# Reworked start-up and drain of the hand-synchronised two-layer conv kernel: partial mixing for the first two images, double-buffered routing weights, reordered prologue and tail

A Trainium2 kernel in raw Bass, reviewed for correctness before it was run.

## The reference

~~~python
import numpy as np
import jax
import jax.numpy as jnp
def _softmax(x, axis=-1):
    return jax.nn.softmax(x, axis=axis)
def _gelu(x):
    return jax.nn.gelu(x, approximate=True)
def _silu(x):
    return jax.nn.silu(x)
def _sigmoid(x):
    return jax.nn.sigmoid(x)
def _layernorm(x, axis=-1, eps=1e-05):
    m = jnp.mean(x, axis=axis, keepdims=True)
    v = jnp.var(x, axis=axis, keepdims=True)
    return (x - m) / jnp.sqrt(v + eps)
def _scatter_add(tgt, idx, src, axis=0):
    return tgt.at[idx].add(src)
def _segment_sum(src, seg, n):
    return jax.ops.segment_sum(src, seg, n)
kernel_name = 'mk_conv_preact_d2_conv_nchw256_r2_5adcac'
def setup_inputs(seed: int=0):
    np.random.seed(seed)
    _w = jnp.asarray
    def _rec_inputs():
        import jax
        import jax.numpy as jnp
        _gk = jax.random.key(seed)
        x = -0.0003929 + 0.9999 * jax.random.normal(jax.random.fold_in(_gk, 1), (16, 128, 32, 32), jnp.float32)
        return x
    x = _rec_inputs()
    def _L0_conv_setup():
        import jax, jax.numpy as jnp
        import numpy as np
        from jax import lax
        BN_EPS = 1e-05
        key = jax.random.key(seed)
        ks = jax.random.split(key, 4)
        B, C1, H, W = (16, 128, 32, 32)
        E, C2, K = (4, 128, 3)
        x = jax.random.normal(ks[0], (B, C1, H, W), dtype=jnp.float32)
        w_route = jax.random.normal(ks[1], (E, C1), dtype=jnp.float32) * 0.02
        b_route = jnp.zeros((E,), dtype=jnp.float32)
        w_experts = jax.random.normal(ks[2], (E, C2, C1, K, K), dtype=jnp.float32) * 0.02
        bn_gamma = jnp.ones((C2,), dtype=jnp.float32)
        bn_beta = jnp.zeros((C2,), dtype=jnp.float32)
        bn_mean = jnp.zeros((C2,), dtype=jnp.float32)
        bn_var = jnp.ones((C2,), dtype=jnp.float32)
        return {'x': x, 'w_route': w_route, 'b_route': b_route, 'w_experts': w_experts, 'bn_gamma': bn_gamma, 'bn_beta': bn_beta, 'bn_mean': bn_mean, 'bn_var': bn_var}
    _L0_conv_all = _L0_conv_setup()
    _L0_conv_in = {k: v for k, v in _L0_conv_all.items() if k in ('w_route', 'b_route', 'w_experts', 'bn_gamma', 'bn_beta', 'bn_mean', 'bn_var')}
    del _L0_conv_all
    def _L1_conv_setup():
        import jax, jax.numpy as jnp
        import numpy as np
        key = jax.random.key(seed)
        kx, kw = jax.random.split(key)
        x = jax.random.normal(kx, (32, 128, 56, 56), dtype=jnp.float32)
        W = jax.random.normal(kw, (128, 128, 3, 3), dtype=jnp.float32)
        return {'x': x, 'W': W}
    _L1_conv_all = _L1_conv_setup()
    _L1_conv_in = {k: v for k, v in _L1_conv_all.items() if k in ('W',)}
    del _L1_conv_all
    return {'x': x, 'L0_conv_w_route': _L0_conv_in['w_route'], 'L0_conv_b_route': _L0_conv_in['b_route'], 'L0_conv_w_experts': _L0_conv_in['w_experts'], 'L0_conv_bn_gamma': _L0_conv_in['bn_gamma'], 'L0_conv_bn_beta': _L0_conv_in['bn_beta'], 'L0_conv_bn_mean': _L0_conv_in['bn_mean'], 'L0_conv_bn_var': _L0_conv_in['bn_var'], 'L1_conv_W': _L1_conv_in['W']}
def reference(x, L0_conv_w_route, L0_conv_b_route, L0_conv_w_experts, L0_conv_bn_gamma, L0_conv_bn_beta, L0_conv_bn_mean, L0_conv_bn_var, L1_conv_W):
    import jax
    import jax.numpy as jnp
    def _L0_conv_ref(x, w_route, b_route, w_experts, bn_gamma, bn_beta, bn_mean, bn_var):
        import jax, jax.numpy as jnp
        import numpy as np
        from jax import lax
        BN_EPS = 1e-05
        pooled = jnp.mean(x, axis=(2, 3))
        routing = jax.nn.sigmoid(pooled @ w_route.T + b_route)
        E, Co, Ci, kh, kw = w_experts.shape
        w = w_experts.reshape(E * Co, Ci, kh, kw)
        pad = kh // 2
        y = lax.conv_general_dilated(x, w, window_strides=(1, 1), padding=[(pad, pad), (pad, pad)], dimension_numbers=('NCHW', 'OIHW', 'NCHW'))
        B, _, Ho, Wo = y.shape
        y = y.reshape(B, E, Co, Ho, Wo)
        out = jnp.einsum('beohw,be->bohw', y, routing)
        inv = bn_gamma / jnp.sqrt(bn_var + BN_EPS)
        out = out * inv[None, :, None, None] + (bn_beta - bn_mean * inv)[None, :, None, None]
        return jax.nn.silu(out)
    def _L1_conv_ref(x, W):
        import jax, jax.numpy as jnp
        import numpy as np
        Wb = jnp.sign(W)
        out = jax.lax.conv_general_dilated(x, Wb, window_strides=(1, 1), padding=((1, 1), (1, 1)), rhs_dilation=(1, 1), dimension_numbers=('NCHW', 'OIHW', 'NCHW'), feature_group_count=1)
        return out
    def _gn(v, G=32, eps=1e-05):
        B_, C_, H_, W_ = v.shape
        g = v.reshape(B_, G, C_ // G, H_, W_)
        m = jnp.mean(g, axis=(2, 3, 4), keepdims=True)
        s = jnp.var(g, axis=(2, 3, 4), keepdims=True)
        return ((g - m) / jnp.sqrt(s + eps)).reshape(v.shape)
    def _ln_c(v, eps=1e-06):
        m = jnp.mean(v, axis=1, keepdims=True)
        s = jnp.var(v, axis=1, keepdims=True)
        return (v - m) / jnp.sqrt(s + eps)
    def _ln_t(v, eps=1e-05):
        m = jnp.mean(v, axis=-1, keepdims=True)
        s = jnp.var(v, axis=-1, keepdims=True)
        return (v - m) / jnp.sqrt(s + eps)
    def _to_tokens(v):
        B_, C_, H_, W_ = v.shape
        return v.reshape(B_, C_, H_ * W_).transpose(0, 2, 1)
    def _from_tokens(t, like):
        B_, C_, H_, W_ = like.shape
        return t.transpose(0, 2, 1).reshape(B_, C_, H_, W_)
    x = x + _L0_conv_ref(_gn(x), L0_conv_w_route, L0_conv_b_route, L0_conv_w_experts, L0_conv_bn_gamma, L0_conv_bn_beta, L0_conv_bn_mean, L0_conv_bn_var)
    x = x + _L1_conv_ref(_gn(x), L1_conv_W)
    return x
_drawn_inputs = setup_inputs
def setup_inputs(seed=0):
    import zlib
    import numpy as np
    out = dict(_drawn_inputs(seed))
    spreads = {'L0_conv_b_route': (0.0, 0.381),
     'L0_conv_bn_gamma': (1.0, 0.2),
     'L0_conv_bn_beta': (0.0, 0.1),
     'L0_conv_bn_mean': (0.0, 0.1),
     'L0_conv_bn_var': (1.0, 0.2)}
    factors = {'L0_conv_w_route': 52.774}
    for name, (base, spread) in spreads.items():
        noise = np.random.default_rng([zlib.crc32(name.encode()), seed]).standard_normal(out[name].shape)
        drawn = base * np.exp(spread * noise) if base else spread * noise
        out[name] = jnp.asarray(drawn.astype(out[name].dtype))
    for name, factor in factors.items():
        out[name] = (out[name] * factor).astype(out[name].dtype)
    return out
~~~

## The kernel before

This version passed the check below.

~~~python
from contextlib import ExitStack
import numpy as np
import concourse.bass as bass
from concourse import mybir
F32 = mybir.dt.float32
F16 = mybir.dt.float16
ALU = mybir.AluOpType
ACT = mybir.ActivationFunctionType
AX_X = mybir.AxisListType.X
B, C, H, W = 16, 128, 32, 32
E, K = 4, 3
HW = H * W
GROUPS = 32
GSIZE = C // GROUPS
PH, PW = H + 2, W + 2
TILES = H // 2
NU = 4
KCO = K * C
BANK = 512
GN_EPS = 1e-5
BN_EPS = 1e-5
ACT_SCALE = 256.0
MORDER = (1, 2, 0, 3)
IN, MID = 0, 1
SQ = 32
SG = SQ // GSIZE
WARM = 10
P_GAMMA, P_BETA, P_MEAN, P_VAR, P_WROUTE, P_BROUTE, P_COLS = 0, 1, 2, 3, 4, 8, 12
def build(nc, x, w_experts, w_sign, params, out):
    x_v = x.rearrange("b c h w -> b c (h w)")
    out_v = out.rearrange("b c h w -> b c (h w)")
    we_v = w_experts.rearrange("p k e x o -> p k e (x o)")
    ws_v = w_sign.rearrange("p y x o -> p (y x o)")
    with ExitStack() as ctx:
        def sb(name, shape, dt=F32):
            return ctx.enter_context(nc.sbuf_tensor(name, shape, dt))
        def psum(name, shape):
            return ctx.enter_context(nc.psum_tensor(name, shape, F32))
        def sem(name):
            return ctx.enter_context(nc.semaphore(name))
        X = sb("X", [C, B * HW])
        UE = sb("UE", [C, E, NU, KCO])
        g1 = sb("g1", [C, E, KCO])
        gsum = sb("gsum", [C, E, KCO])
        U = [sb(f"U{p}", [C, NU, KCO]) for p in range(2)]
        xn = sb("xn", [C, PH, PW])
        V = [sb(f"V{p}", [C, NU, TILES, PW]) for p in range(2)]
        m1s = sb("m1s", [C, BANK])
        m12 = sb("m12", [C, 2, BANK])
        y = sb("y", [C, H, W])
        hn = sb("hn", [C, HW])
        hi = [sb(f"hi{p}", [C, PH, PW], F16) for p in range(2)]
        lo = [sb(f"lo{p}", [C, PH, PW], F16) for p in range(2)]
        ws_raw = sb("ws_raw", [C, K * KCO])
        ws_pos = sb("ws_pos", [C, K * KCO], F16)
        ws_neg = sb("ws_neg", [C, K * KCO], F16)
        ws = sb("ws", [C, K * KCO], F16)
        prm = sb("prm", [C, P_COLS])
        ones = sb("ones", [C, C])
        nhalf = sb("nhalf", [C, 2])
        bn_ve = sb("bn_ve", [C, 1])
        bn_rs = sb("bn_rs", [C, 1])
        bn_scale = sb("bn_scale", [C, 1])
        bn_mscale = sb("bn_mscale", [C, 1])
        bn_shift = sb("bn_shift", [C, 1])
        stat = sb("stat", [C, 2 * SQ])
        nmean = sb("nmean", [C, 2])
        statT = sb("statT", [C, 2 * SQ])
        gsumT = sb("gsumT", [C, SG])
        dev2T = sb("dev2T", [C, SQ])
        spreadT = sb("spreadT", [C, SQ])
        gspreadT = sb("gspreadT", [C, SG])
        normT = sb("normT", [C, 3 * SQ])
        norm = sb("norm", [C, 3 * SQ])
        rstd = sb("rstd", [C, 2])
        gbias = sb("gbias", [C, 2])
        mean, var = stat[:, 0:2], stat[:, SQ:SQ + 2]
        ve, ngmean, dev_in = norm[:, 0:2], norm[:, SQ:SQ + 2], norm[:, 2 * SQ + IN:2 * SQ + IN + 1]
        contrib = sb("contrib", [C, E])
        pooled = sb("pooled", [C, E])
        bshare = sb("bshare", [C, E])
        wroute = sb("wroute", [C, E])
        junk = sb("junk", [C, HW])
        th = sb("th", [C, E])
        warm_out = sb("warm_out", [C, 1])
        hsum = sb("hsum", [C, 1])
        route = sb("route", [C, E])
        pm = [psum(f"pm{k}", [C, BANK]) for k in range(NU)]
        pc = psum("pc", [C, 2, BANK])
        ps_route = psum("ps_route", [C, BANK])
        ps_warm = psum("ps_warm", [C, BANK])
        ps_logits = ps_route[:, 0:E]
        x_loaded = [sem("x_loaded0"), sem("x_loaded1")]
        we_loaded = [sem(f"we_loaded{e}") for e in range(E)]
        ws_loaded = sem("ws_loaded")
        prm_loaded = sem("prm_loaded")
        stored = sem("stored")
        zeroed = sem("zeroed")
        bn_ve_ready = sem("bn_ve_ready")
        bn_rs_ready = sem("bn_rs_ready")
        bn_ready = sem("bn_ready")
        g1_halved = sem("g1_halved")
        gsum_ready = sem("gsum_ready")
        ue_ready = sem("ue_ready")
        ws_ready = sem("ws_ready")
        mean_in_ready = sem("mean_in_ready")
        mean_mid_ready = sem("mean_mid_ready")
        nmean_in_ready = sem("nmean_in_ready")
        nmean_mid_ready = sem("nmean_mid_ready")
        var_in_ready = sem("var_in_ready")
        var_mid_ready = sem("var_mid_ready")
        statT_ready = sem("statT_ready")
        gsumT_ready = sem("gsumT_ready")
        dev2T_ready = sem("dev2T_ready")
        spreadT_ready = sem("spreadT_ready")
        gspreadT_ready = sem("gspreadT_ready")
        normT_ready = sem("normT_ready")
        norm_ready = sem("norm_ready")
        rstd_ready = sem("rstd_ready")
        gbias_ready = sem("gbias_ready")
        contrib_ready = sem("contrib_ready")
        pooled_ready = sem("pooled_ready")
        plogits_ready = sem("plogits_ready")
        route_prm_ready = sem("route_prm_ready")
        tanh_ready = sem("tanh_ready")
        route_ready = sem("route_ready")
        xn_ready = sem("xn_ready")
        v_ready = sem("v_ready")
        mix_first = sem("mix_first")
        mixed = sem("mixed")
        m_ready = sem("m_ready")
        m1_copied = sem("m1_copied")
        m12_ready = sem("m12_ready")
        y_ready = sem("y_ready")
        silu_ready = sem("silu_ready")
        h_ready = sem("h_ready")
        hn_ready = sem("hn_ready")
        hi_ready = sem("hi_ready")
        lo_ready = sem("lo_ready")
        conv_ready = sem("conv_ready")
        out_ready = sem("out_ready")
        def img(i):
            return X[:, bass.ts(i, HW)]
        def has(i):
            return not isinstance(i, int) or 0 <= i < B
        def wait(eng, s, n):
            if not isinstance(n, int) or n > 0:
                eng.wait_ge(s, n)
        def at(i, n):
            return isinstance(i, int) and i == n
        def apart(eng):
            eng.wait_ge(prm_loaded, 16)
        def chained(t):
            return has(t + 2) or has(t)
        def mixed_by(i):
            return (E - 1) * (i + 1) + (NU - 1) * (E - 1)
        def pipeline(eng, step):
            lo_t, hi_t = 2, B - 2
            for t in range(-2, lo_t):
                step(t, t % 2)
            with eng.Fori(lo_t, hi_t - 1, 2) as t:
                step(t, 0)
                step(t + 1, 1)
            for t in range(hi_t, B + 2):
                step(t, t % 2)
        block = ctx.enter_context(nc.Block())
        @block.sync
        def _(sp):
            def load(i, p):
                sp.dma_start(img(i), x_v[i, :, :]).then_inc(x_loaded[p], 16)
            load(0, 0)
            sp.dma_start(prm[:], params).then_inc(prm_loaded, 16)
            for e in range(E):
                sp.dma_start(UE[:, e, 0, :], we_v[:, 0, e, :]).then_inc(we_loaded[e], 16)
                sp.dma_start(UE[:, e, NU - 1, :], we_v[:, 2, e, :]).then_inc(we_loaded[e], 16)
                sp.dma_start(g1[:, e, :], we_v[:, 1, e, :]).then_inc(we_loaded[e], 16)
                if e == 1:
                    load(1, 1)
            sp.dma_start(ws_raw[:], ws_v).then_inc(ws_loaded, 16)
            with sp.Fori(2, B - 1, 2) as i:
                for p in range(2):
                    sp.wait_ge(x_loaded[p], i * 8)
                    load(i + p, p)
            with sp.Fori(0, B - 1) as i:
                sp.wait_ge(out_ready, i + 1)
                sp.dma_start(out_v[i, :, :], img(i)).then_inc(stored, 16)
            for half in range(2):
                sp.wait_ge(out_ready, B + half)
                cols = slice(half * BANK, (half + 1) * BANK)
                sp.dma_start(out_v[B - 1, :, cols], img(B - 1)[:, cols]).then_inc(stored, 16)
            sp.wait_ge(stored, 16 * (B + 1))
        @block.gpsimd
        def _(pool):
            nc.gpsimd.memset(nhalf[:], -0.5).then_inc(zeroed, 1)
            nc.gpsimd.memset(ones[:], 1.0).then_inc(zeroed, 1)
            for buf in (xn, *hi, *lo):
                nc.gpsimd.memset(buf[:, 0:PH:PH - 1, :], 0.0).then_inc(zeroed, 1)
                nc.gpsimd.memset(buf[:, 1:PH - 1, 0:PW:PW - 1], 0.0).then_inc(zeroed, 1)
            nc.gpsimd.memset(stat[:], 0.0).then_inc(zeroed, 1)
            for p in range(2):
                nc.gpsimd.memset(V[p][:].rearrange("p k t w -> p (k t) w")[:, :, 0:PW:PW - 1], 0.0).then_inc(zeroed, 1)
            pool.wait_ge(zeroed, 1)
            pool.wait_ge(bn_ve_ready, 1)
            nc.gpsimd.tensor_tensor(bn_rs[:], bn_ve[:], nhalf[:, 0:1], ALU.pow).then_inc(bn_rs_ready, 1)
            def expert(e):
                pool.wait_ge(we_loaded[e], 48)
                nc.gpsimd.tensor_tensor(gsum[:, e, :], UE[:, e, 0, :], UE[:, e, NU - 1, :], ALU.add) \
                  .then_inc(gsum_ready, 1)
            def sign_weights():
                pool.wait_ge(ws_loaded, 16)
                nc.gpsimd.tensor_scalar(ws_pos[:], ws_raw[:], 0.0, None, ALU.is_gt).then_inc(ws_ready, 1)
                nc.gpsimd.tensor_scalar(ws_neg[:], ws_raw[:], 0.0, None, ALU.is_lt).then_inc(ws_ready, 1)
                pool.wait_ge(ws_ready, 2)
                nc.gpsimd.tensor_tensor(ws[:], ws_pos[:], ws_neg[:], ALU.subtract).then_inc(ws_ready, 1)
            def step(t, p):
                if at(t, -2):
                    expert(0)
                    expert(1)
                if at(t, -1):
                    expert(2)
                    expert(3)
                if at(t, 0):
                    sign_weights()
                if chained(t):
                    pool.wait_ge(norm_ready, t + 3)
                    nc.gpsimd.tensor_tensor(rstd[:], ve, nhalf[:], ALU.pow).then_inc(rstd_ready, 1)
            pipeline(pool, step)
        @block.tensor
        def _(pe):
            def warm():
                for n in range(WARM):
                    nc.tensor.matmul(ps_warm[:, 0:C], ones[:], ones[:], start=True, stop=True)
            def route_logits(i):
                if has(i):
                    pe.wait_ge(pooled_ready, i + 1)
                    nc.tensor.matmul(ps_logits, ones[:], pooled[:], start=True, stop=True) \
                      .then_inc(plogits_ready, 1)
            def condconv_row(t, p, n):
                if not has(t):
                    return
                k = MORDER[n]
                pe.wait_ge(v_ready, NU * t + n + 1)
                if at(t, 0):
                    pe.wait_ge(mixed, (E - 1) * (n + 1))
                elif n == 0:
                    pe.wait_ge(mixed, mixed_by(t))
                if k == 1:
                    wait(pe, m1_copied, t)
                elif k == 2:
                    wait(pe, m12_ready, 2 * t)
                else:
                    wait(pe, y_ready, 2 * t - (1 if k == 0 else 0))
                for kx in range(K):
                    mm = nc.tensor.matmul(pm[k][:], U[p][:, k, kx * C:(kx + 1) * C],
                                          V[p][:, k, :, kx:kx + W], start=(kx == 0), stop=(kx == K - 1))
                mm.then_inc(m_ready, 1)
            def sign_conv(i, p, n):
                part, half, tap = n // (2 * K * K), n // (K * K) % 2, n % (K * K)
                ky, kx = tap // K, tap % K
                if n == 0:
                    pe.wait_ge(hi_ready, i + 1)
                    wait(pe, out_ready, i)
                if n == 2 * K * K:
                    pe.wait_ge(lo_ready, i + 1)
                r = half * (H // 2) + ky
                mm = nc.tensor.matmul(pc[:, half, :], ws[:, tap * C:(tap + 1) * C],
                                      (hi, lo)[part][p][:, r:r + H // 2, kx:kx + W],
                                      start=(part == 0 and tap == 0), stop=(part == 1 and tap == K * K - 1))
                if part == 1 and tap == K * K - 1:
                    mm.then_inc(conv_ready, 1)
            def step(t, p):
                if at(t, -2) or at(t, -1):
                    route_logits(t + 1)
                    if at(t, -1):
                        warm()
                    return
                condconv_row(t, p, 0)
                route_logits(t + 1)
                for n in range(1, NU):
                    condconv_row(t, p, n)
                if at(t, 1):
                    pe.wait_ge(ws_ready, 3)
                if has(t - 1):
                    for n in range(4 * K * K):
                        sign_conv(t - 1, 1 - p, n)
            pe.wait_ge(zeroed, 2)
            pe.wait_ge(prm_loaded, 16)
            pipeline(pe, step)
        @block.scalar
        def _(act):
            def stats_in(i, p):
                if has(i):
                    apart(act)
                    act.wait_ge(x_loaded[p], 16 * (i // 2 + 1) if isinstance(i, int) else 8 * (i - p) + 16)
                    wait(act, statT_ready, i)
                    nc.scalar.activation(junk[:], img(i), ACT.Identity, scale=1.0 / HW,
                                         accum_out=mean[:, IN:IN + 1]).then_inc(mean_in_ready, 1)
                    act.wait_ge(mean_in_ready, i + 1)
                    channel_var(i, IN, nmean_in_ready, var_in_ready)
            def stats_mid(i):
                if has(i):
                    act.wait_ge(mean_mid_ready, i + 1)
                    act.wait_ge(statT_ready, i + 2)
                    channel_var(i, MID, nmean_mid_ready, var_mid_ready)
            def channel_var(i, col, nmean_ready, var_ready):
                c = slice(col, col + 1)
                nc.scalar.activation(nmean[:, c], mean[:, c], ACT.Copy, scale=-HW ** -0.5).then_inc(nmean_ready, 1)
                apart(act)
                act.wait_ge(nmean_ready, i + 1)
                nc.scalar.activation(junk[:], img(i), ACT.Square, bias=nmean[:, c], scale=HW ** -0.5,
                                     accum_out=var[:, c]).then_inc(var_ready, 1)
            def normalise(i):
                if has(i):
                    apart(act)
                    act.wait_ge(gbias_ready, i + 1)
                    nc.scalar.activation(xn[:, 1:1 + H, 1:1 + W],
                                         img(i).rearrange("p (h w) -> p h w", h=H), ACT.Identity,
                                         bias=gbias[:, IN:IN + 1], scale=rstd[:, IN:IN + 1]).then_inc(xn_ready, 1)
            def routing(i):
                if has(i):
                    act.wait_ge(plogits_ready, i + 1)
                    nc.scalar.activation(th[:], ps_logits, ACT.Tanh, scale=0.5).then_inc(tanh_ready, 1)
                    act.wait_ge(tanh_ready, i + 1)
                    if not at(i, 0):
                        act.wait_ge(mixed, mixed_by(i - 1))
                    nc.scalar.activation(route[:], th[:], ACT.Copy, bias=0.5, scale=0.5).then_inc(route_ready, 1)
            def mix(i, p):
                if has(i):
                    act.wait_ge(route_ready, i + 1)
                    if at(i, 0):
                        act.wait_ge(ue_ready, 2)
                    wait(act, m_ready, NU * (i - 1))
                    nc.scalar.activation(U[p][:].rearrange("p k n -> p (k n)"),
                                         UE[:, 0, :, :].rearrange("p k n -> p (k n)"), ACT.Copy,
                                         scale=route[:, 0:1]).then_inc(mix_first, 1)
            def split(i, p):
                if has(i):
                    apart(act)
                    act.wait_ge(gbias_ready, i + 3)
                    nc.scalar.activation(hi[p][:, 1:1 + H, 1:1 + W],
                                         img(i).rearrange("p (h w) -> p h w", h=H), ACT.Identity,
                                         bias=gbias[:, MID:MID + 1], scale=rstd[:, MID:MID + 1]).then_inc(hi_ready, 1)
                    nc.scalar.activation(hn[:], img(i), ACT.Identity, bias=gbias[:, MID:MID + 1],
                                         scale=rstd[:, MID:MID + 1]).then_inc(hn_ready, 1)
            def halve_g1(e):
                act.wait_ge(we_loaded[e], 48)
                nc.scalar.mul(g1[:, e, :], g1[:, e, :], 0.5).then_inc(g1_halved, 1)
            def copy_m1(i):
                if has(i):
                    act.wait_ge(m_ready, NU * i + 1)
                    wait(act, m12_ready, 2 * i)
                    nc.scalar.copy(m1s[:], pm[1][:]).then_inc(m1_copied, 1)
            def silu(i):
                if has(i):
                    act.wait_ge(y_ready, 2 * i + 2)
                    nc.scalar.activation(y[:], y[:], ACT.Silu, bias=bn_shift[:, 0:1],
                                         scale=bn_scale[:, 0:1]).then_inc(silu_ready, 1)
            def step(t, p):
                if at(t, -1):
                    halve_g1(0)
                    halve_g1(1)
                normalise(t + 1)
                if at(t, -1):
                    halve_g1(2)
                routing(t + 1)
                mix(t + 1, 1 - p)
                if at(t, -1):
                    halve_g1(3)
                copy_m1(t)
                split(t - 1, 1 - p)
                stats_in(t + 2, p)
                if at(t, 0):
                    act.wait_ge(bn_ready, 4)
                silu(t)
                stats_mid(t)
            act.wait_ge(zeroed, 1)
            nc.scalar.activation(warm_out[:], nhalf[:, 0:1], ACT.Silu)
            act.wait_ge(zeroed, 15)
            pipeline(act, step)
        @block.vector
        def _(dve):
            v = nc.vector
            def chain_start(t):
                if not chained(t):
                    return
                n = t + 3
                groups = lambda ap: ap.rearrange("p (g k) -> p g k", k=GSIZE)
                spread_out = lambda ap: ap[:].unsqueeze(2).to_broadcast([C, SG, GSIZE])
                devT = normT[:, 2 * SQ:3 * SQ]
                if has(t + 2):
                    dve.wait_ge(var_in_ready, t + 3)
                if has(t):
                    dve.wait_ge(mean_mid_ready, t + 1)
                    dve.wait_ge(var_mid_ready, t + 1)
                v.transpose(statT[:], stat[:]).then_inc(statT_ready, 1)
                dve.wait_ge(statT_ready, n)
                v.tensor_reduce(gsumT[:], groups(statT[:, 0:SQ]), AX_X, ALU.add).then_inc(gsumT_ready, 1)
                dve.wait_ge(gsumT_ready, n)
                v.scalar_tensor_tensor(out=groups(devT), in0=spread_out(gsumT), scalar=-1.0 / GSIZE,
                                       in1=groups(statT[:, 0:SQ]), op0=ALU.mult, op1=ALU.add) \
                 .then_inc(normT_ready, 1)
                v.tensor_scalar(groups(normT[:, SQ:2 * SQ]), spread_out(gsumT), -1.0 / GSIZE, None, ALU.mult) \
                 .then_inc(normT_ready, 1)
                dve.wait_ge(normT_ready, 3 * n - 2)
                v.tensor_tensor(dev2T[:], devT, devT, ALU.mult).then_inc(dev2T_ready, 1)
                dve.wait_ge(dev2T_ready, n)
                v.tensor_tensor(spreadT[:], dev2T[:], statT[:, SQ:2 * SQ], ALU.add).then_inc(spreadT_ready, 1)
                dve.wait_ge(spreadT_ready, n)
                v.tensor_reduce(gspreadT[:], groups(spreadT[:]), AX_X, ALU.add).then_inc(gspreadT_ready, 1)
                dve.wait_ge(gspreadT_ready, n)
                v.tensor_scalar(groups(normT[:, 0:SQ]), spread_out(gspreadT), 1.0 / (GSIZE * ACT_SCALE ** 2),
                                GN_EPS / ACT_SCALE ** 2, ALU.mult, ALU.add).then_inc(normT_ready, 1)
                dve.wait_ge(normT_ready, 3 * n)
                v.transpose(norm[:], normT[:]).then_inc(norm_ready, 1)
            def chain_end(t):
                if not chained(t):
                    return
                dve.wait_ge(rstd_ready, t + 3)
                v.tensor_tensor(gbias[:], ngmean, rstd[:], ALU.mult).then_inc(gbias_ready, 1)
                if has(t + 2):
                    v.tensor_scalar(contrib[:], wroute[:], dev_in, rstd[:, IN:IN + 1], ALU.mult, ALU.mult) \
                     .then_inc(contrib_ready, 1)
                    dve.wait_ge(contrib_ready, t + 3)
                    v.tensor_tensor(pooled[:], contrib[:], bshare[:], ALU.add).then_inc(pooled_ready, 1)
            def expert(e):
                dve.wait_ge(gsum_ready, e + 1)
                dve.wait_ge(g1_halved, e + 1)
                for k, op in ((1, ALU.add), (2, ALU.subtract)):
                    v.scalar_tensor_tensor(out=UE[:, e, k, :], in0=gsum[:, e, :], scalar=0.5, in1=g1[:, e, :],
                                           op0=ALU.mult, op1=op).then_inc(ue_ready, 1)
            def transform(i, p, k):
                if not has(i):
                    return
                if k == MORDER[0]:
                    dve.wait_ge(xn_ready, i + 1)
                    wait(dve, m_ready, NU * (i - 1))
                a, b, op = ((0, 2, ALU.subtract), (1, 2, ALU.add), (2, 1, ALU.subtract), (1, 3, ALU.subtract))[k]
                v.tensor_tensor(V[p][:, k, :, 1:1 + W], xn[:, a:a + H - 1:2, 1:1 + W],
                                xn[:, b:b + H - 1:2, 1:1 + W], op).then_inc(v_ready, 1)
            def mix_first_image(n):
                k = MORDER[n]
                dve.wait_ge(mix_first, 1)
                dve.wait_ge(ue_ready, 2 * E)
                for e in range(1, E):
                    if e > 1:
                        dve.wait_ge(mixed, (E - 1) * n + e - 1)
                    v.scalar_tensor_tensor(out=U[0][:, k, :], in0=UE[:, e, k, :], scalar=route[:, e:e + 1],
                                           in1=U[0][:, k, :], op0=ALU.mult, op1=ALU.add).then_inc(mixed, 1)
            def mix(i, p, e):
                if has(i):
                    if e == 1:
                        dve.wait_ge(mix_first, i + 1)
                    else:
                        dve.wait_ge(mixed, mixed_by(i) - E + e)
                    u = U[p][:].rearrange("p k n -> p (k n)")
                    v.scalar_tensor_tensor(out=u, in0=UE[:, e, :, :].rearrange("p k n -> p (k n)"),
                                           scalar=route[:, e:e + 1], in1=u, op0=ALU.mult, op1=ALU.add) \
                     .then_inc(mixed, 1)
            def low_part(i, p):
                if has(i):
                    dve.wait_ge(hn_ready, i + 1)
                    dve.wait_ge(hi_ready, i + 1)
                    wait(dve, conv_ready, 2 * i - 2)
                    v.tensor_tensor(lo[p][:, 1:1 + H, 1:1 + W], hn[:].rearrange("p (h w) -> p h w", h=H),
                                    hi[p][:, 1:1 + H, 1:1 + W], ALU.subtract).then_inc(lo_ready, 1)
            def inverse(i, part):
                if not has(i):
                    return
                rows = y[:].rearrange("p (t two) w -> p two t w", two=2)
                view = lambda ap: ap.rearrange("p (t w) -> p t w", t=TILES)
                if part == 0:
                    dve.wait_ge(m1_copied, i + 1)
                    dve.wait_ge(m_ready, NU * i + 2)
                    wait(dve, y_ready, 2 * i)
                    v.tensor_tensor(m12[:, 0, :], m1s[:], pm[2][:], ALU.add).then_inc(m12_ready, 1)
                    v.tensor_tensor(m12[:, 1, :], m1s[:], pm[2][:], ALU.subtract).then_inc(m12_ready, 1)
                elif part == 1:
                    dve.wait_ge(m12_ready, 2 * i + 1)
                    dve.wait_ge(m_ready, NU * i + 3)
                    v.tensor_tensor(rows[:, 0, :, :], view(m12[:, 0, :]), view(pm[0][:]), ALU.add).then_inc(y_ready, 1)
                else:
                    dve.wait_ge(m12_ready, 2 * i + 2)
                    dve.wait_ge(m_ready, NU * i + 4)
                    v.tensor_tensor(rows[:, 1, :, :], view(m12[:, 1, :]), view(pm[3][:]), ALU.subtract) \
                     .then_inc(y_ready, 1)
            def residual(i):
                if has(i):
                    dve.wait_ge(silu_ready, i + 1)
                    v.scalar_tensor_tensor(out=img(i), in0=y[:].rearrange("p h w -> p (h w)"), scalar=1.0, in1=img(i),
                                           op0=ALU.mult, op1=ALU.add, accum_out=hsum[:]).then_inc(h_ready, 1)
                    dve.wait_ge(h_ready, i + 1)
                    v.tensor_scalar(mean[:, MID:MID + 1], hsum[:], 1.0 / HW, None, ALU.mult).then_inc(mean_mid_ready, 1)
            def output(i):
                if has(i):
                    dve.wait_ge(conv_ready, 2 * i + 2)
                    v.scalar_tensor_tensor(out=img(i), in0=pc[:].rearrange("p a n -> p (a n)"),
                                           scalar=1.0 / ACT_SCALE, in1=img(i), op0=ALU.mult, op1=ALU.add) \
                     .then_inc(out_ready, 1)
            def output_last():
                for half in range(2):
                    dve.wait_ge(conv_ready, 2 * B - 1 + half)
                    part = img(B - 1)[:, half * BANK:(half + 1) * BANK]
                    v.scalar_tensor_tensor(out=part, in0=pc[:, half, :], scalar=1.0 / ACT_SCALE, in1=part,
                                           op0=ALU.mult, op1=ALU.add).then_inc(out_ready, 1)
            def step(t, p):
                if at(t, B + 1):
                    output_last()
                    return
                output(t - 2)
                if not at(t, 0):
                    chain_end(t - 1)
                if at(t, -1):
                    expert(1)
                for k in MORDER:
                    transform(t + 1, 1 - p, k)
                if at(t, -1):
                    expert(2)
                    expert(3)
                    mix_first_image(0)
                    chain_start(-1)
                    mix_first_image(1)
                    chain_end(-1)
                    mix_first_image(2)
                    mix_first_image(3)
                    return
                mix(t + 1, 1 - p, 1)
                inverse(t, 0)
                inverse(t, 1)
                mix(t + 1, 1 - p, 2)
                inverse(t, 2)
                low_part(t - 1, 1 - p)
                residual(t)
                mix(t + 1, 1 - p, 3)
                chain_start(t)
                if at(t, -2):
                    expert(0)
            dve.wait_ge(prm_loaded, 16)
            v.tensor_scalar(bn_ve[:], prm[:, P_VAR:P_VAR + 1], BN_EPS, None, ALU.add).then_inc(bn_ve_ready, 1)
            v.tensor_scalar(bshare[:], prm[:, P_BROUTE:P_BROUTE + E], 1.0 / C, None, ALU.mult) \
             .then_inc(route_prm_ready, 1)
            v.tensor_scalar(wroute[:], prm[:, P_WROUTE:P_WROUTE + E], 1.0 / ACT_SCALE, None, ALU.mult) \
             .then_inc(route_prm_ready, 1)
            dve.wait_ge(bn_rs_ready, 1)
            v.tensor_tensor(bn_scale[:], bn_rs[:], prm[:, P_GAMMA:P_GAMMA + 1], ALU.mult).then_inc(bn_ready, 1)
            dve.wait_ge(bn_ready, 1)
            v.tensor_tensor(bn_mscale[:], bn_scale[:], prm[:, P_MEAN:P_MEAN + 1], ALU.mult).then_inc(bn_ready, 1)
            dve.wait_ge(bn_ready, 2)
            v.tensor_tensor(bn_shift[:], prm[:, P_BETA:P_BETA + 1], bn_mscale[:], ALU.subtract).then_inc(bn_ready, 1)
            v.tensor_scalar(bn_scale[:], bn_scale[:], 1.0 / ACT_SCALE, None, ALU.mult).then_inc(bn_ready, 1)
            dve.wait_ge(route_prm_ready, 2)
            dve.wait_ge(zeroed, 15)
            pipeline(dve, step)
def kernel(x, L0_conv_w_route, L0_conv_b_route, L0_conv_w_experts, L0_conv_bn_gamma, L0_conv_bn_beta,
           L0_conv_bn_mean, L0_conv_bn_var, L1_conv_W):
    import concourse.bacc as bacc
    from concourse.bass_utils import run_bass_kernel_spmd
    lay = np.ascontiguousarray
    bn = [np.asarray(a)[:, None] for a in (L0_conv_bn_gamma, L0_conv_bn_beta, L0_conv_bn_mean, L0_conv_bn_var)]
    params = bn + [np.asarray(L0_conv_w_route).T, np.broadcast_to(np.asarray(L0_conv_b_route)[None, :], (C, E))]
    arrays = {
        "x": lay(x),
        "w_experts": lay(np.transpose(np.asarray(L0_conv_w_experts), (2, 3, 0, 4, 1))),
        "w_sign": lay(np.transpose(np.asarray(L1_conv_W), (1, 2, 3, 0))),
        "params": lay(np.concatenate(params, axis=1)),
    }
    nc = bacc.Bacc("TRN2", target_bir_lowering=False, num_devices=1)
    args = [nc.dram_tensor(n, a.shape, mybir.dt.from_np(a.dtype), kind="ExternalInput").ap() for n, a in arrays.items()]
    out = nc.dram_tensor("out", (B, C, H, W), F32, kind="ExternalOutput").ap()
    build(nc, *args, out)
    r = run_bass_kernel_spmd(nc, [arrays], core_ids=[0])
    return r.results[0]["out"]
~~~

## The change

The change shortens the pipeline's fill and drain. Expert kernels for images 0 and 1 are mixed in three parts, so TensorE can start its first products before the whole mix is done. Routing weights get one buffer per image parity, so ScalarE can prepare the next image's weights earlier. The first VectorE steps become explicit schedules, warm-up matmuls are split around the first routing product, and the last full step computes its normalisation bias before the previous output.

~~~diff
--- before.py
+++ after.py
@@ -20,12 +20,14 @@
 GN_EPS = 1e-5
 BN_EPS = 1e-5
 ACT_SCALE = 256.0
 MORDER = (1, 2, 0, 3)
+MIX_PARTS = ((slice(1, 2), slice(2, 3), slice(0, NU, 3)), (slice(1, 2), slice(2, 3), slice(0, NU, 3)))
+MIX_PART_OF = (0, 1, 2, 2)
 IN, MID = 0, 1
 SQ = 32
 SG = SQ // GSIZE
-WARM = 10
+WARM = (6, 14)
 P_GAMMA, P_BETA, P_MEAN, P_VAR, P_WROUTE, P_BROUTE, P_COLS = 0, 1, 2, 3, 4, 8, 12
 def build(nc, x, w_experts, w_sign, params, out):
     x_v = x.rearrange("b c h w -> b c (h w)")
     out_v = out.rearrange("b c h w -> b c (h w)")
@@ -83,9 +85,9 @@
         junk = sb("junk", [C, HW])
         th = sb("th", [C, E])
         warm_out = sb("warm_out", [C, 1])
         hsum = sb("hsum", [C, 1])
-        route = sb("route", [C, E])
+        route = [sb(f"route{p}", [C, E]) for p in range(2)]
         pm = [psum(f"pm{k}", [C, BANK]) for k in range(NU)]
         pc = psum("pc", [C, 2, BANK])
         ps_route = psum("ps_route", [C, BANK])
         ps_warm = psum("ps_warm", [C, BANK])
@@ -151,10 +153,14 @@
         def apart(eng):
             eng.wait_ge(prm_loaded, 16)
         def chained(t):
             return has(t + 2) or has(t)
+        def parts_before(i):
+            if isinstance(i, int):
+                return sum(len(MIX_PARTS[j]) if j < len(MIX_PARTS) else 1 for j in range(i))
+            return i + sum(len(parts) - 1 for parts in MIX_PARTS)
         def mixed_by(i):
-            return (E - 1) * (i + 1) + (NU - 1) * (E - 1)
+            return (E - 1) * parts_before(i + 1)
         def pipeline(eng, step):
             lo_t, hi_t = 2, B - 2
             for t in range(-2, lo_t):
                 step(t, t % 2)
@@ -173,10 +179,9 @@
             for e in range(E):
                 sp.dma_start(UE[:, e, 0, :], we_v[:, 0, e, :]).then_inc(we_loaded[e], 16)
                 sp.dma_start(UE[:, e, NU - 1, :], we_v[:, 2, e, :]).then_inc(we_loaded[e], 16)
                 sp.dma_start(g1[:, e, :], we_v[:, 1, e, :]).then_inc(we_loaded[e], 16)
-                if e == 1:
-                    load(1, 1)
+            load(1, 1)
             sp.dma_start(ws_raw[:], ws_v).then_inc(ws_loaded, 16)
             with sp.Fori(2, B - 1, 2) as i:
                 for p in range(2):
                     sp.wait_ge(x_loaded[p], i * 8)
@@ -226,10 +231,10 @@
                     nc.gpsimd.tensor_tensor(rstd[:], ve, nhalf[:], ALU.pow).then_inc(rstd_ready, 1)
             pipeline(pool, step)
         @block.tensor
         def _(pe):
-            def warm():
-                for n in range(WARM):
+            def warm(products):
+                for n in range(products):
                     nc.tensor.matmul(ps_warm[:, 0:C], ones[:], ones[:], start=True, stop=True)
             def route_logits(i):
                 if has(i):
                     pe.wait_ge(pooled_ready, i + 1)
@@ -239,10 +244,10 @@
                 if not has(t):
                     return
                 k = MORDER[n]
                 pe.wait_ge(v_ready, NU * t + n + 1)
-                if at(t, 0):
-                    pe.wait_ge(mixed, (E - 1) * (n + 1))
+                if isinstance(t, int) and t < len(MIX_PARTS):
+                    pe.wait_ge(mixed, (E - 1) * (parts_before(t) + MIX_PART_OF[n] + 1))
                 elif n == 0:
                     pe.wait_ge(mixed, mixed_by(t))
                 if k == 1:
                     wait(pe, m1_copied, t)
@@ -269,16 +274,18 @@
                 if part == 1 and tap == K * K - 1:
                     mm.then_inc(conv_ready, 1)
             def step(t, p):
                 if at(t, -2) or at(t, -1):
+                    if at(t, -1):
+                        warm(WARM[0])
                     route_logits(t + 1)
                     if at(t, -1):
-                        warm()
+                        warm(WARM[1])
                     return
-                condconv_row(t, p, 0)
-                route_logits(t + 1)
-                for n in range(1, NU):
+                for n in range(NU):
                     condconv_row(t, p, n)
+                    if n == (1 if at(t, 0) else 0):
+                        route_logits(t + 1)
                 if at(t, 1):
                     pe.wait_ge(ws_ready, 3)
                 if has(t - 1):
                     for n in range(4 * K * K):
@@ -315,25 +322,29 @@
                     act.wait_ge(gbias_ready, i + 1)
                     nc.scalar.activation(xn[:, 1:1 + H, 1:1 + W],
                                          img(i).rearrange("p (h w) -> p h w", h=H), ACT.Identity,
                                          bias=gbias[:, IN:IN + 1], scale=rstd[:, IN:IN + 1]).then_inc(xn_ready, 1)
-            def routing(i):
+            def routing(i, p):
                 if has(i):
                     act.wait_ge(plogits_ready, i + 1)
                     nc.scalar.activation(th[:], ps_logits, ACT.Tanh, scale=0.5).then_inc(tanh_ready, 1)
                     act.wait_ge(tanh_ready, i + 1)
-                    if not at(i, 0):
-                        act.wait_ge(mixed, mixed_by(i - 1))
-                    nc.scalar.activation(route[:], th[:], ACT.Copy, bias=0.5, scale=0.5).then_inc(route_ready, 1)
+                    if not isinstance(i, int) or i >= 2:
+                        act.wait_ge(mixed, mixed_by(i - 2))
+                    nc.scalar.activation(route[p][:], th[:], ACT.Copy, bias=0.5, scale=0.5).then_inc(route_ready, 1)
             def mix(i, p):
                 if has(i):
                     act.wait_ge(route_ready, i + 1)
                     if at(i, 0):
                         act.wait_ge(ue_ready, 2)
+                        for rows in MIX_PARTS[0]:
+                            nc.scalar.activation(U[p][:, rows, :], UE[:, 0, rows, :], ACT.Copy,
+                                                 scale=route[p][:, 0:1]).then_inc(mix_first, 1)
+                        return
                     wait(act, m_ready, NU * (i - 1))
                     nc.scalar.activation(U[p][:].rearrange("p k n -> p (k n)"),
                                          UE[:, 0, :, :].rearrange("p k n -> p (k n)"), ACT.Copy,
-                                         scale=route[:, 0:1]).then_inc(mix_first, 1)
+                                         scale=route[p][:, 0:1]).then_inc(mix_first, 1)
             def split(i, p):
                 if has(i):
                     apart(act)
                     act.wait_ge(gbias_ready, i + 3)
@@ -356,18 +367,19 @@
                     nc.scalar.activation(y[:], y[:], ACT.Silu, bias=bn_shift[:, 0:1],
                                          scale=bn_scale[:, 0:1]).then_inc(silu_ready, 1)
             def step(t, p):
                 if at(t, -1):
-                    halve_g1(0)
-                    halve_g1(1)
+                    for e in range(E - 1):
+                        halve_g1(e)
+                if at(t, 0):
+                    copy_m1(t)
                 normalise(t + 1)
                 if at(t, -1):
-                    halve_g1(2)
-                routing(t + 1)
+                    halve_g1(E - 1)
+                routing(t + 1, 1 - p)
                 mix(t + 1, 1 - p)
-                if at(t, -1):
-                    halve_g1(3)
-                copy_m1(t)
+                if not at(t, 0):
+                    copy_m1(t)
                 split(t - 1, 1 - p)
                 stats_in(t + 2, p)
                 if at(t, 0):
                     act.wait_ge(bn_ready, 4)
@@ -421,14 +433,14 @@
                     v.tensor_scalar(contrib[:], wroute[:], dev_in, rstd[:, IN:IN + 1], ALU.mult, ALU.mult) \
                      .then_inc(contrib_ready, 1)
                     dve.wait_ge(contrib_ready, t + 3)
                     v.tensor_tensor(pooled[:], contrib[:], bshare[:], ALU.add).then_inc(pooled_ready, 1)
-            def expert(e):
-                dve.wait_ge(gsum_ready, e + 1)
-                dve.wait_ge(g1_halved, e + 1)
-                for k, op in ((1, ALU.add), (2, ALU.subtract)):
-                    v.scalar_tensor_tensor(out=UE[:, e, k, :], in0=gsum[:, e, :], scalar=0.5, in1=g1[:, e, :],
-                                           op0=ALU.mult, op1=op).then_inc(ue_ready, 1)
+            def expert(e, k):
+                if k == 1:
+                    dve.wait_ge(gsum_ready, e + 1)
+                    dve.wait_ge(g1_halved, e + 1)
+                v.scalar_tensor_tensor(out=UE[:, e, k, :], in0=gsum[:, e, :], scalar=0.5, in1=g1[:, e, :],
+                                       op0=ALU.mult, op1=ALU.add if k == 1 else ALU.subtract).then_inc(ue_ready, 1)
             def transform(i, p, k):
                 if not has(i):
                     return
                 if k == MORDER[0]:
@@ -436,26 +448,26 @@
                     wait(dve, m_ready, NU * (i - 1))
                 a, b, op = ((0, 2, ALU.subtract), (1, 2, ALU.add), (2, 1, ALU.subtract), (1, 3, ALU.subtract))[k]
                 v.tensor_tensor(V[p][:, k, :, 1:1 + W], xn[:, a:a + H - 1:2, 1:1 + W],
                                 xn[:, b:b + H - 1:2, 1:1 + W], op).then_inc(v_ready, 1)
-            def mix_first_image(n):
-                k = MORDER[n]
-                dve.wait_ge(mix_first, 1)
-                dve.wait_ge(ue_ready, 2 * E)
+            def mix_part(i, n):
+                rows = MIX_PARTS[i][n]
+                dve.wait_ge(mix_first, n + 1 if i == 0 else len(MIX_PARTS[0]) + i)
+                dve.wait_ge(ue_ready, 2 * E - (1 if i == 0 and n == 0 else 0))
                 for e in range(1, E):
                     if e > 1:
-                        dve.wait_ge(mixed, (E - 1) * n + e - 1)
-                    v.scalar_tensor_tensor(out=U[0][:, k, :], in0=UE[:, e, k, :], scalar=route[:, e:e + 1],
-                                           in1=U[0][:, k, :], op0=ALU.mult, op1=ALU.add).then_inc(mixed, 1)
+                        dve.wait_ge(mixed, (E - 1) * (parts_before(i) + n) + e - 1)
+                    v.scalar_tensor_tensor(out=U[i][:, rows, :], in0=UE[:, e, rows, :], scalar=route[i][:, e:e + 1],
+                                           in1=U[i][:, rows, :], op0=ALU.mult, op1=ALU.add).then_inc(mixed, 1)
             def mix(i, p, e):
                 if has(i):
                     if e == 1:
-                        dve.wait_ge(mix_first, i + 1)
+                        dve.wait_ge(mix_first, i + len(MIX_PARTS[0]))
                     else:
                         dve.wait_ge(mixed, mixed_by(i) - E + e)
                     u = U[p][:].rearrange("p k n -> p (k n)")
                     v.scalar_tensor_tensor(out=u, in0=UE[:, e, :, :].rearrange("p k n -> p (k n)"),
-                                           scalar=route[:, e:e + 1], in1=u, op0=ALU.mult, op1=ALU.add) \
+                                           scalar=route[p][:, e:e + 1], in1=u, op0=ALU.mult, op1=ALU.add) \
                      .then_inc(mixed, 1)
             def low_part(i, p):
                 if has(i):
                     dve.wait_ge(hn_ready, i + 1)
@@ -505,36 +517,64 @@
             def step(t, p):
                 if at(t, B + 1):
                     output_last()
                     return
-                output(t - 2)
-                if not at(t, 0):
-                    chain_end(t - 1)
-                if at(t, -1):
-                    expert(1)
-                for k in MORDER:
-                    transform(t + 1, 1 - p, k)
-                if at(t, -1):
-                    expert(2)
-                    expert(3)
-                    mix_first_image(0)
-                    chain_start(-1)
-                    mix_first_image(1)
-                    chain_end(-1)
-                    mix_first_image(2)
-                    mix_first_image(3)
-                    return
-                mix(t + 1, 1 - p, 1)
-                inverse(t, 0)
-                inverse(t, 1)
-                mix(t + 1, 1 - p, 2)
-                inverse(t, 2)
-                low_part(t - 1, 1 - p)
-                residual(t)
-                mix(t + 1, 1 - p, 3)
-                chain_start(t)
                 if at(t, -2):
-                    expert(0)
+                    chain_start(t)
+                    for k in (1, 2):
+                        expert(0, k)
+                elif at(t, -1):
+                    first_kernels()
+                elif at(t, 0):
+                    first_image()
+                else:
+                    if at(t, B):
+                        chain_end(t - 1)
+                        output(t - 2)
+                    else:
+                        output(t - 2)
+                        chain_end(t - 1)
+                    for k in MORDER:
+                        transform(t + 1, 1 - p, k)
+                    mix(t + 1, 1 - p, 1)
+                    inverse(t, 0)
+                    inverse(t, 1)
+                    mix(t + 1, 1 - p, 2)
+                    inverse(t, 2)
+                    low_part(t - 1, 1 - p)
+                    residual(t)
+                    mix(t + 1, 1 - p, 3)
+                    chain_start(t)
+            def first_kernels():
+                chain_end(-2)
+                for k in (1, 2):
+                    expert(1, k)
+                transform(0, 0, 1)
+                for k in (1, 2):
+                    expert(2, k)
+                expert(3, 1)
+                mix_part(0, 0)
+                transform(0, 0, 2)
+                expert(3, 2)
+                mix_part(0, 1)
+                chain_start(-1)
+                transform(0, 0, 0)
+                transform(0, 0, 3)
+                chain_end(-1)
+                mix_part(0, 2)
+            def first_image():
+                transform(1, 1, 1)
+                transform(1, 1, 2)
+                mix_part(1, 0)
+                mix_part(1, 1)
+                inverse(0, 0)
+                inverse(0, 1)
+                inverse(0, 2)
+                transform(1, 1, 0)
+                transform(1, 1, 3)
+                residual(0)
+                mix_part(1, 2)
+                chain_start(0)
             dve.wait_ge(prm_loaded, 16)
             v.tensor_scalar(bn_ve[:], prm[:, P_VAR:P_VAR + 1], BN_EPS, None, ALU.add).then_inc(bn_ve_ready, 1)
             v.tensor_scalar(bshare[:], prm[:, P_BROUTE:P_BROUTE + E], 1.0 / C, None, ALU.mult) \
              .then_inc(route_prm_ready, 1)
~~~

## The check

The check is the build for the chip, then a run in the instruction-level simulator with its race detector on. The run must end, and the outputs must be finite and agree with the reference within bounds. The ways it can end:

A. it passes
B. a data race: two accesses to the same memory (SBUF, PSUM or DRAM) that nothing orders, a PSUM bank conflict among them
C. a semaphore race: a wait that different increments can meet, or an increment or clear that is not ordered with a wait and can change what the wait sees
D. deadlock or hang: instructions wait on each other for ever, whether the build finds the cycle, the simulator stops, or the run times out
E. NaN or inf turns up in an output or on the way
F. wrong values: finite, but they differ from the reference by more than the check allows
G. a read of memory that was never written or still holds another tile's data, or an access out of bounds
H. the build refuses the kernel: no space, an operand or instruction that the hardware rules do not allow, or a check of the builder such as low-precision accumulation
I. the chip stops the program with an error

## The review, before the run

**Mix counters.** `parts_before` gives 0, 3, 6, 7 for images 0 to 3, so `mixed_by` gives 9, 18, 21. The symbolic branch gives 3·(i+1+4), which is 21 at i=2 and 54 at i=13. Both match the integer sums. VectorE alone increments `mixed`: 9 for image 0, 9 for image 1, then 3 per image. In `mix`, `mixed_by(i) - E + e` for i=2, e=2 is 19, exactly the count after e=1.

**`mix_first`.** Image 0 adds three and every later image adds one. The waits are `n + 1` for image 0, 4 for image 1 and `i + len(MIX_PARTS[0])` after that, so 5 for image 2. All agree.

**`ue_ready`.** `mix_part(0, 0)` waits for 7. By then VectorE has issued two for each of experts 0 to 2 plus `expert(3, 1)`, which is 7. `expert(3, 2)` comes before the wait for 8. Rows 0 and 3 come from DMA and are covered through `gsum_ready` on VectorE and `halve_g1` on ScalarE.

**TensorE rows.** Image 0 waits for 3, 6, 9, 9 and image 1 for 12, 15, 18, 18, matching `MIX_PART_OF`. The transforms are still issued in the order 1, 2, 0, 3, so the `v_ready` indices hold.

**`route`.** Image i reuses the buffer of image i-2, and ScalarE waits `mixed_by(i - 2)` first. That covers VectorE's reads. It also covers ScalarE's own read, because `mixed` follows `mix_first`.

**U and V reuse.** `wait(act, m_ready, NU * (i - 1))` and the same wait in `transform` are unchanged. Images 0 and 1 use fresh buffers.

**`xn`.** `normalise(1)` waits for `gbias_ready` 2. That increment comes from `chain_end(-1)`, which follows `transform(0, 0, 3)` on VectorE. For image 2, `chain_end(0)` is in step 1, after the late transforms in `first_image`. This relies on in-order completion on VectorE, as the earlier version's steady loop did.

**Deadlock in the prologue.**
- ScalarE's early `copy_m1(0)` needs only `m_ready` 1, which needs `mix_part(0, 0)` and one transform. Both need only ScalarE's step -1.
- `stats_in(1)` precedes that copy, so `chain_start(-1)` can finish.
- `mix_part(1, 0)` needs `plogits_ready` 2. TensorE issues that product after row 1 of image 0 and needs `pooled_ready` 2 from `chain_end(-1)`.
- `inverse(0, 2)` precedes `residual(0)`, so SiLU gets `y_ready` 2.
- No cycle was found.

**PSUM.** Rewrites of `pm` for image 1 wait for `m1_copied` 1, `m12_ready` 2 and `y_ready` 1 and 2. The Trainium skill's "PSUM — Partial Sum Buffer" page asks for guarding by bank and quadrant. Each `pm` tile fills its own bank, and the seven PSUM tensors use eight banks. `ps_route` is rewritten only after a chain that includes the previous `tanh_ready` wait.

**Tail swap.** At t=16, `chain_end(15)` now precedes `output(14)`, so `split(15)` may overwrite `hi[1]` earlier. Its last readers are `sign_conv(13)` and `low_part(13)`. `output(13)` in step 15 already waited for `conv_ready` 28, which closes image 13. `low_part(14)` in step 15 closes `hn`. `sign_conv(15)` still waits for `out_ready` 15, and `output(14)` needs only `conv_ready` 30 from TensorE's step 15.

**Loads.** Moving `load(1, 1)` later only delays `x_loaded[1]`, and every reader waits for it.

**Shapes.** `slice(0, NU, 3)` selects rows 0 and 3 as [C, 2, 384] on all operands. Border memsets such as `0:PH:PH - 1` already use the same ceiling rule.

**Numerics.** Each element has the same operations in the same expert order, so no value should move.

**Least trusted place.** The strided part `slice(0, NU, 3)` of `U[0]` is written by ScalarE, then by VectorE, while VectorE or TensorE uses rows 1 and 2. The bytes are disjoint. Only a detector that took bounding ranges instead of the access pattern would object.

A 86%, B 6%, C 2%, D 3%, E 0.5%, F 1%, G 0.5%, H 0.8%, I 0.2%

Forecast: A

## The result

The version passed the check.

## An earlier try

An earlier version of this change failed with a data race:

~~~text
RaceCondition: Single-core race (core 0)
READ(xn) without proper synchronization with prior op WRITE(xn) which is Activation instruction #19, but this READ is only synchronized with Activation instructions through #17.
Prior Instruction I-684 : ACT Activation wait:S[gbias_ready]>=2 out=[dt.float32@xn_set+35:[[1156, 128], [34, 32], [1, 32]]] in=[dt.float32@X_set+1024:[[16384, 128], [1, 1024]], dt.float32@gbias_set:[[2, 128], [1, 1]], dt.float32@rstd_set:[[2, 128], [1, 1]], 0] func=ActivationFunctionType.Identity  update:S[xn_ready]++1
Current Instruction I-1025 : DVE TensorTensor out=[dt.float32@V0_set+1633:[[2176, 128], [34, 16], [1, 32]]] in=[dt.float32@xn_set+35:[[1156, 128], [68, 16], [1, 32]], dt.float32@xn_set+103:[[1156, 128], [68, 16], [1, 32]]] op=AluOpType.subtract  update:S[v_ready]++1
~~~

From that version to this one:

~~~diff
--- before.py
+++ after.py
@@ -558,8 +558,8 @@
                 mix_part(0, 1)
                 chain_start(-1)
                 transform(0, 0, 0)
+                transform(0, 0, 3)
                 chain_end(-1)
-                transform(0, 0, 3)
                 mix_part(0, 2)
             def first_image():
                 transform(1, 1, 1)
~~~

## Why

**The `xn` buffer decides this change, and the earlier try shows it.** `xn` has one copy. `transform(0, 0, k)` reads image 0 from it on VectorE, and `normalise(1)` rewrites it on ScalarE. Apart from `prm_loaded`, `normalise` waits only on `act.wait_ge(gbias_ready, i + 1)`, which is 2 for image 1. The second `gbias_ready` increment is the first instruction of `chain_end(-1)`. ScalarE has no wait on `v_ready`, and the early `copy_m1(0)` orders it only after `transform(0, 0, 1)`. For the other three reads the position of `chain_end(-1)` in VectorE's program is the whole protection.

In the earlier try `chain_end(-1)` stood before `transform(0, 0, 3)`. The report names exactly that pair:
- The writer waits for `gbias_ready>=2` and writes `xn` at offset 35, rows 1 to 32.
- The reader writes `V0` at 1633, which is 3·16·34 + 1, so row k = 3. It reads `xn` at 35 and 103, which are padded rows 1 and 3, column 1.

Counting ScalarE's calls from one agrees with "through #17":
- the warm-up activation is 1 and `stats_in(0)` is 2 to 4;
- three halvings are 5 to 7, `normalise(0)` is 8 and the last halving is 9;
- `routing(0)` is 10 and 11, and the three mix parts are 12 to 14;
- `stats_in(1)` is 15 to 17, `copy_m1(0)` is 18 and `normalise(1)` is 19.

`chain_start(-1)` waits for `var_in_ready` 2, which is call 17. Nothing later on VectorE, before that read, waited for call 19. Swapping the two lines puts all four reads ahead of the increment, and this version passes.

**The same hazard for image 2.** `normalise(2)` needs `gbias_ready` 3, from `chain_end(0)` in step 1. The late `transform(1, 1, 0)` and `transform(1, 1, 3)` are in `first_image`, one step earlier. Moving `residual(0)`, `chain_start(0)` and `chain_end(0)` ahead of them would reopen the hazard (not run).

**Mix counts.** `parts_before` gives 3, 6, 7 parts through images 0, 1, 2, so `mixed_by` is 9, 18, 21. The symbolic branch adds 4 extra parts, so `mixed_by(i)` agrees from i = 1 on. The old constant would have given 15 for image 1 and 18 for image 2. TensorE could then have read image 2's `U` before the last of its three VectorE additions (not run); the wait for `lo_ready` 1 in `sign_conv(0)` already follows the first two.

**Routing weights.** Image 1's `routing` has no `mixed` wait, and `chain_end(-1)`, which releases its product, precedes `mix_part(0, 2)`. With one `route` buffer its write could overtake image 0's last mix part (not run). From image 2 on, `pooled_ready` i + 1 comes after image i-1's mix in VectorE's order, and `act.wait_ge(mixed, mixed_by(i - 2))` covers the reuse of the buffer.

**Partial rows.** TensorE waits for 3, 6, 9, 9 on image 0 and 12, 15, 18, 18 on image 1. `MIX_PART_OF` sends both last rows to part 2, which holds rows 0 and 3. `mix_part(0, 0)` waits for `ue_ready` 7, and seven increments precede it in VectorE's order.

**Early `copy_m1(0)`.** It needs `m_ready` 1, hence `mixed` 3 and one transform. Both need nothing of ScalarE beyond its step -1, so no cycle forms.

**Tail swap.** `chain_end(15)` now precedes `output(14)`. Its `gbias` release lets `split(15)` rewrite `hi[1]` and `hn`. VectorE's step 15 ran `output(13)`, which waited for `conv_ready` 28, and `low_part(14)`. The old `gbias` is also dead: `chain_start(15)` waited for `var_mid_ready` 16, which follows `split(14)` on ScalarE.

**Not settled.** The earlier try stopped at the race, so its effect on the output is unknown. No run shown tried any other order or removed a wait, so the remaining explanations rest on reading. No timing is shown.

## On a chip

The simulator accepted VectorE program order as what places the `xn` reads before a later VectorE instruction's `gbias_ready` increment. The Trainium skill's "TensorE: Matmul & The Clock Gate" page describes the VectorE queue as strict first-in, first-out, which supports that order. No chip run of this kernel is shown, so its behaviour and speed there remain open.

## The review in hindsight

The review was right, and the step that decided it was its `xn` paragraph: "That increment comes from `chain_end(-1)`, which follows `transform(0, 0, 3)` on VectorE." That is the order whose reversal failed in the earlier try. The paragraph also carried the check on to image 2 and named its support as in-order completion on VectorE.

Two real flaws remain. It named the strided `slice(0, NU, 3)` as the least trusted place, although, as it said itself, those bytes are disjoint. The `xn` order, held by two neighbouring lines with no semaphore from reader to writer, deserved that mention. In the tail it checked `hi` and `hn` but not the earlier overwrite of `gbias`, which is safe through `var_mid_ready`.

## What to carry to other kernels

When a prologue is re-ordered by hand, find each single-copy buffer whose writer waits on a semaphore that its readers do not raise. There, the position of the increment after the last read may be the only ordering, and moving one call across it can be enough for a race, as the earlier try showed. Check every late read against the increment that releases the next overwrite, for each image that the special schedule covers.
